# A change to a kernel

A Trainium2 kernel in raw Bass. Each change is traced through the code before it is run; then its result is given, and at the end why.

## The inputs

From the reference program:

~~~python
kernel_name = 'mk_lm_tower_d1_tok_ids768_r4_e81b64'
~~~

The reference program's inputs, by name, type and shape:

~~~text
x: int32 [1, 2048]
L0_tok_emb: float32 [8000, 192]
L0_tok_norm_w: float32 [2, 192]
L0_tok_in_proj_w: float32 [2, 192, 768]
L0_tok_conv_w: float32 [2, 384, 1, 4]
L0_tok_conv_b: float32 [2, 384]
L0_tok_x_proj_w: float32 [2, 384, 44]
L0_tok_dt_proj_w: float32 [2, 12, 384]
L0_tok_dt_proj_b: float32 [2, 384]
L0_tok_A_log: float32 [2, 384, 16]
L0_tok_D: float32 [2, 384]
L0_tok_out_proj_w: float32 [2, 384, 192]
L0_attn_in_w: float32 [192, 768]
L0_attn_conv_w: float32 [384, 1, 4]
L0_attn_conv_b: float32 [384]
L0_attn_xproj_w: float32 [384, 129]
L0_attn_A_log: float32 [384, 64]
L0_attn_dt_bias: float32 [384]
L0_attn_D: float32 [384]
L0_attn_out_w: float32 [384, 192]
L0_ffn_w_router: float32 [4, 192]
L0_ffn_gamma1: float32 [192]
L0_ffn_beta1: float32 [192]
L0_ffn_w1: float32 [1344, 192]
L0_ffn_b1: float32 [1344]
L0_ffn_w2: float32 [384, 960]
L0_ffn_b2: float32 [384]
~~~

## The kernel

This version passes the check below. Parts that the changes do not touch are left out, as marked.

~~~python
from contextlib import ExitStack
import numpy as np
import concourse.bass as bass
from concourse import mybir
F32 = mybir.dt.float32
BF16 = mybir.dt.bfloat16
I32 = mybir.dt.int32
ALU = mybir.AluOpType
ACT = mybir.ActivationFunctionType
AX_X = mybir.AxisListType.X
P = 128
L = 2048
C = 192
V = 8000
CH = C // 2
DI = 2 * C
NJ = DI // P
CK = 512
NC = L // CK
TAPS = 4
TOK_N, TOK_R = 16, 12
ATT_N = 64
BLOCK_N = (TOK_N, TOK_N, ATT_N)
BLOCK_R = (TOK_R, TOK_R, 1)
STEP0 = (0, NC * TOK_N, 2 * NC * TOK_N, 2 * NC * TOK_N + NC * ATT_N)
NB = 3
A_LOG_MAX = 85.0
A_SLOTS, H_SLOTS = 2, 4
LAG = 3
E = 4
WIDTH = [C // 2 ** (E - 1 - e) for e in range(E)]
CAP = L // 2
HEADS, HD = 12, 16
HID = 4 * C
F1 = HID + 3 * C
F2 = HID + C
HG = 4
NG = HEADS // HG
KT = L // P
PARTS = 3
PAIRS = ((0, 0), (0, 1), (1, 0), (1, 1), (0, 2), (2, 0))
KR = len(PAIRS) * HD
SEARCH_BITS, SEARCH_ROUNDS = 5, 6
MAX_RING = 3
def part_stack(t, part, group, lo, hi):
    return t[32 * part:32 * part + 32, group, lo:hi]
def build(nc, x, emb, norm_w, w_in, conv_w, conv_b, x_proj, dt_w, dt_b, a_log, d_skip, w_out, ffn, consts, out):
    with ExitStack() as ctx:
        def sb(name, shape, dt=F32):
            return ctx.enter_context(nc.sbuf_tensor(name, shape, dt))
        def sem(name):
            return ctx.enter_context(nc.semaphore(name))
        bank = ctx.enter_context(nc.psum_tensor("bank", [P, 8, CK], F32))
# ... lines 54 to 70 left out
        state = sb("state", [P, ATT_N, NJ])
# ... lines 72 to 96 left out
        RW = NJ * L
        xr = region[:, 0:NJ * (L + TAPS - 1)].rearrange("p (j t) -> p j t", j=NJ)
        dtu = xr[:, :, TAPS - 1:]
# ... lines 100 to 104 left out
        a_slot = scratch[:, 0:A_SLOTS * NJ * CK].rearrange("p (s j t) -> p s j t", s=A_SLOTS, j=NJ)
        h_slot = scratch[:, A_SLOTS * NJ * CK:].rearrange("p (s j t) -> p s j t", s=H_SLOTS, j=NJ)
        square = scratch[0:CH, 0:2 * L].rearrange("p (i t) -> p i t", i=2)
        rstd = scratch[0:CH, 2 * L:3 * L]
        soft = scratch[:, 0:NJ * L].rearrange("p (j t) -> p j t", j=NJ)
        parts = scratch[:, NJ * L:NJ * L + 3 * L // 2].bitcast(BF16).rearrange("p (s t) -> p s t", s=3)
        dt_low = dtu[0:TOK_R, 0, :]
        left = scratch[:, 0:L]
        tok_rows = scratch[:, 0:L // P * C].rearrange("p (b c) -> p b c", b=L // P)
# ... lines 114 to 127 left out
        def q_cols(c, head, n, at=0):
            return bass.ds(c * (HG * CK) + (head * CK + at), n)
        p_slot = scratch[:, 0:2 * L].rearrange("p (s h t) -> p s h t", s=4, h=2)
        prob_bc = scratch[:, 0:L]
# ... lines 132 to 143 left out
        qk_dram = nc.dram_tensor("qk_parts", (2, HEADS, KR, L), BF16, kind="Internal").ap()
# ... lines 145 to 161 left out
        s_rstd = sem("s_rstd")
        s_norm = sem("s_norm")
        s_inproj = sem("s_inproj")
        s_inproj_out = sem("s_inproj_out")
        s_conv = sem("s_conv")
        s_u = sem("s_u")
        s_bc_rows = sem("s_bc_rows")
        s_split = sem("s_split")
        s_stack = sem("s_stack")
        s_dt_in = sem("s_dt_in")
        s_dt_sb = sem("s_dt_sb")
        s_dt_proj = sem("s_dt_proj")
        s_dt_x = sem("s_dt_x")
        s_u_ln = sem("s_u_ln")
        s_dtu = sem("s_dtu")
        s_a_log = sem("s_a_log")
        s_a_mat = sem("s_a_mat")
        s_a_ready = sem("s_a_ready")
        s_diag = sem("s_diag")
        s_b_bc = sem("s_b_bc")
        s_c_bc = sem("s_c_bc")
        s_b_used = sem("s_b_used")
        s_c_row = sem("s_c_row")
        s_a = sem("s_a")
        s_scan = sem("s_scan")
        s_carry = sem("s_carry")
        s_hc = sem("s_hc")
        s_ysum = sem("s_ysum")
        s_y = sem("s_y")
        s_outproj = sem("s_outproj")
        s_v = sem("s_v")
        s_act = sem("s_act")
        s_fin_t = sem("s_fin_t")
        s_fin = sem("s_fin")
        s_out = sem("s_out")
        s_pool = sem("s_pool")
        f_w_raw = sem("f_w_raw")
        f_ffn_c = sem("f_ffn_c")
        f_ffn_v = sem("f_ffn_v")
        f_w2_sum = sem("f_w2_sum")
        f_w_turn = sem("f_w_turn")
        f_w_turned = sem("f_w_turned")
        f_logit = sem("f_logit")
        f_probs = sem("f_probs")
        f_prob_t = sem("f_prob_t")
        f_prob_bc = sem("f_prob_bc")
# ... lines 208 to 247 left out
        def ck(c):
            return slice(c * CK, (c + 1) * CK)
        def bn(b, rows=P):
            return bank[0:rows, b, :]
        block = ctx.enter_context(nc.Block())
        @block.sync
        def _(sp):
            sp.dma_start(idx_rows[:], x.rearrange("a (b p) -> (a b) p", p=P)).then_inc(s_idx, 16)
            sp.dma_start(ident[:], consts["ident"]).then_inc(s_const, 16)
            sp.dma_start(fold[:], consts["fold"]).then_inc(s_const, 16)
            for t, name in ((width_mask, "width_mask"), (group_ones, "group_ones"), (sum_pick, "sum_pick"),
                            (search_off, "search_off")):
                sp.dma_start(t[:], consts[name]).then_inc(f_ffn_c, 16)
            for i, name in enumerate(("gamma", "beta")):
                sp.dma_start(ffn_rows[2 * i:2 * i + 2, :], ffn[name].rearrange("(i p) -> i p", i=2)).then_inc(s_vec, 16)
            sp.dma_start(ffn_rows[4:8, :], ffn["b2"].rearrange("(i p) -> i p", i=4)).then_inc(s_vec, 16)
            for i in range(2):
                with nc.allow_non_contiguous_dma(reason="768 numbers"):
                    sp.dma_start(w_router_sb[:, i, :], ffn["w_router"][:, i * CH:(i + 1) * CH].rearrange("e p -> p e")).then_inc(f_ffn_c, 16)
            for k in range(2):
                sp.dma_start(norm_rows[2 * k:2 * k + 2, :], norm_w[k].rearrange("(i p) -> i p", i=2)).then_inc(s_vec, 16)
                sp.dma_start(w_dt_sb[:, k, :], dt_w[k]).then_inc(s_small, 16)
            for k in range(NB):
                sp.dma_start(conv_w_sb[:, k], conv_w[k].rearrange("(j p) a b -> p j (a b)", p=P)).then_inc(s_small, 16)
                for i, v in enumerate((conv_b, d_skip, dt_b)):
                    row = (i * NB + k) * NJ
                    sp.dma_start(vec_rows[row:row + NJ, :], v[k].rearrange("(j p) -> j p", p=P)).then_inc(s_vec, 16)
                sp.dma_start(a_sb[k][:], a_log[k].rearrange("(j p) n -> p j n", p=P)).then_inc(s_small, 16)
                sp.dma_start(w_x_sb[k][:], x_proj[k].rearrange("(j p) n -> p j n", p=P)).then_inc(s_small, 16)
                sp.dma_start(w_out_sb[:, k], w_out[k].rearrange("(j p) n -> p j n", p=P)).then_inc(s_small, 16)
            stacked = 0
            for k in range(NB):
                if k:
                    sp.wait_ge(s_inproj, 6 * NC * k)
                sp.dma_start(w_in_sb[:], w_in[k].rearrange("(i p) n -> p i n", i=2)).then_inc(s_win, 16)
                sp.wait_ge(s_split, NC * (k + 1))
                for g in range(max(1, 2 * BLOCK_N[k] // 32)):
                    for part in range(3):
                        sp.dma_start(part_stack(stack, part, g, 0, L),
                                     parts[32 * g:32 * g + 32, part, :]).then_inc(s_stack, 16)
            sp.wait_ge(s_resid, NC * (NB + 1))
            sp.dma_start(w1t[CH:CH + 1, 1, :], ffn["b1"].rearrange("(a f) -> a f", a=1)).then_inc(f_ffn_c, 16)
            sp.dma_start(w1_raw, ffn["w1"].rearrange("(b p) c -> p b c", p=CH)).then_inc(f_w_raw, 16)
            sp.dma_start(w2_raw, ffn["w2"].rearrange("(b p) f -> p b f", p=CH)).then_inc(f_w_raw, 16)
            for tile in range(4):
                side, half = tile // 2, tile % 2
                sp.wait_ge(f_qk_lo, NC * (tile + 1))
                for j, pair in enumerate(PAIRS):
                    sp.dma_start(qk_dram[side, 6 * half:6 * half + 6, HD * j:HD * j + HD, :],
                                 qk_part[:, tile % 2, pair[side], :]).then_inc(f_qk_store[tile], 16)
            def put_maxima(step, c):
                sp.wait_ge(f_mxrow, step + 1)
                for a in range(3):
                    sp.dma_start(q_stack[KR + a:KR + a + 1, q_cols(c, 0, HG * CK)], max_row[:, a, :]).then_inc(f_qrow, 16)
            for g in range(NG):
                with sp.Fori(0, NC) as c:
                    put_maxima(c + g * NC, c)
            for b in range(L // P):
                sp.wait_ge(s_fin, b + 1)
                sp.dma_start(out[0, b * P:(b + 1) * P, :], tok_rows[:, b, :]).then_inc(s_out, 16)
            sp.wait_ge(s_out, 16 * (L // P))
        SMALL_DMAS = 16 * (2 + NB * 4)
        STACKED = [0]
        for k in range(NB):
            STACKED.append(STACKED[-1] + 16 * 3 * max(1, 2 * BLOCK_N[k] // 32))
        def steps(eng, k, emit, c):
            n = BLOCK_N[k]
            emit(0, range(4), True)
            if n > 4:
                halves = [(4, min(n, 32))] + ([(32, n)] if n > 32 else [])
                for lo, hi in halves:
                    with eng.Fori(lo // 4, hi // 4) as turn:
                        emit(turn * 4, range(4), False, lo)
        @block.gpsimd
        def _(pool):
            pool.wait_ge(s_idx_ok, 2)
            for b in range(L // P):
                pool.indirect_dma_start(tok_rows[:, b, :], None, emb,
                                        bass.IndirectOffsetOnAxis(idx[:, b:b + 1], 0)).then_inc(s_rows[b * P // CK], 16)
            for k in range(NB):
                n = BLOCK_N[k]
                for c in range(NC):
                    base = STEP0[k] + c * n
                    with pool.Fori(0, n // 4) as turn:
                        s = turn * 4
                        for i in range(4):
                            pool.wait_ge(s_carry, s + (base + i + 1))
                            pool.wait_ge(s_c_row, s + (base + i + 1))
                            cr = c_row[:, i % 2, :].unsqueeze(1).broadcast_to([P, NJ, CK])
                            pool.tensor_tensor(h_slot[:, i], h_slot[:, i], cr, ALU.mult).then_inc(s_hc, 1)
            pool.wait_ge(f_w_turned, 32)
            pool.memset(v_sb, 0.0).then_inc(f_v_pad, 1)
            pool.wait_ge(f_v_pad, 1)
            pool.memset(v_sb[:, :, :, HD:HD + 1], 1.0).then_inc(f_v_pad, 1)
            for tile in range(4):
                for c in range(NC):
                    pool.wait_ge(f_qk_mid, NC * tile + c + 1)
                    pool.tensor_tensor(qk_part[:, tile % 2, 2, ck(c)], qk_left[:, ck(c)], qk_part[:, tile % 2, 1, ck(c)],
                                       ALU.subtract).then_inc(f_qk_lo, 1)
            for tile in range(4):
                pool.wait_ge(f_qk_store[tile], 16 * len(PAIRS))
            def load_k(g):
                pool.dma_start(k_stack[g % 2][0:KR], qk_dram[1, HG * g:HG * g + HG].rearrange("h r t -> r h t")).then_inc(f_kload[g % 2], 16)
            def load_q(g, c):
                pool.dma_start(q_stack[0:KR, q_cols(c, 0, HG * CK)].rearrange("r (h t) -> r h t", h=HG),
                               qk_dram[0, HG * g:HG * g + HG, :, ck(c)].rearrange("h r t -> r h t")).then_inc(f_qload[c], 16)
            load_k(0)
            for c in range(NC):
                load_q(0, c)
            load_k(1)
            for i in range(2):
                pool.memset(k_stack[i][KR:KR + 3], 1.0).then_inc(f_k_pad, 1)
            for g in range(NG - 1):
                for c in range(NC):
                    pool.wait_ge(f_p, 2 * KT * (NC * g + c + 1) + P0)
                    load_q(g + 1, c)
                if g + 2 < NG:
                    load_k(g + 2)
        @block.scalar
        def _(act):
            def norm_act(r):
                src = xn if r < 4 else yw[0:CH]
                for c in range(NC):
                    if r < 2:
                        act.wait_ge(s_resid, NC * r + (c + 1 if r else NC))
                        src = resid
                    else:
                        act.wait_ge(s_centered, NC * (r - 2) + c + 1)
                    act.activation(square[:, :, ck(c)], src[:, :, ck(c)], ACT.Square).then_inc(s_square, 1)
                for c in range(NC):
                    act.wait_ge(s_inv, NC * r + c + 1)
                    act.activation(rstd[:, ck(c)], rstd[:, ck(c)], ACT.Sqrt).then_inc(s_rstd, 1)
            for k in range(NB):
                n = BLOCK_N[k]
                norm_act(k)
                for m in range(2 * NJ):
                    for c in range(NC):
                        item = m * NC + c
                        act.wait_ge(s_inproj, 6 * NC * k + item + 1)
                        if m < NJ:
                            act.activation(dtu[:, m, ck(c)], bn(item % 8), ACT.Copy).then_inc(s_inproj_out, 1)
                        else:
                            act.activation(gate[:, m - NJ, ck(c)], bn(item % 8), ACT.Silu).then_inc(s_inproj_out, 1)
                for j in range(NJ):
                    act.wait_ge(s_conv, NJ * k + j + 1)
                    act.activation(u[:, j, :], u[:, j, :], ACT.Silu, bias=vec_sb[:, 0, k, j:j + 1]).then_inc(s_u, 1)
                R = BLOCK_R[k]
                for c in range(NC):
                    act.wait_ge(s_dt_in, NC * k + c + 1)
                    act.activation(dt_low[0:R, ck(c)], bn(4 + c, R), ACT.Copy).then_inc(s_dt_sb, 1)
                act.wait_ge(s_a_log, k + 1)
                act.activation(a_sb[k][:], a_sb[k][:], ACT.Exp).then_inc(s_a_mat, 1)
                for j in range(NJ):
                    act.wait_ge(s_dt_x, NC * (NJ * k + j + 1))
                    act.activation(soft[:, j, :], delta[:, j, :], ACT.Abs).then_inc(s_act, 1)
                    act.wait_ge(s_act, 2 * NJ * k + 2 * j + 1)
                    act.activation(soft[:, j, :], soft[:, j, :], ACT.Exp, scale=-1.0).then_inc(s_act, 1)
                act.wait_ge(s_act, 2 * NJ * (k + 1))
                for j in range(NJ):
                    act.activation(dtu[:, j, :], soft[:, j, :], ACT.Ln, bias=1.0).then_inc(s_u_ln, 1)
                act.wait_ge(s_a_ready, k + 1)
                act.wait_ge(s_dtu, NJ * (k + 1))
                for c in range(NC):
                    base = STEP0[k] + c * n
                    def scan_act(s, us, first, lo=0):
                        for i in us:
                            if not first or i >= A_SLOTS or k + c:
                                act.wait_ge(s_scan, s + (base + i + 1 - A_SLOTS))
                            for j in range(NJ):
                                ins = act.activation(a_slot[:, i % 2, j, :], delta[:, j, ck(c)], ACT.Exp,
                                                     scale=a_sb[k][:, j, bass.ds(s + i, 1)])
                            ins.then_inc(s_a, 1)
                            act.wait_ge(s_c_bc, s + (base + i + 1))
                            if not first or i >= 2 or k + c:
                                act.wait_ge(s_hc, s + (base + i - 1))
                            act.activation(c_row[:, i % 2, :], bn(4), ACT.Copy).then_inc(s_c_row, 1)
                    steps(act, k, scan_act, c)
            norm_act(3)
            norm_act(4)
            act.wait_ge(f_logit, 2)
            act.activation(probs[:], probs[:], ACT.Exp).then_inc(f_probs, 1)
            for c in range(NC):
                act.wait_ge(f_prob_t, c + 1)
                act.activation(prob_bc[:, ck(c)], bn(4 + c), ACT.Copy).then_inc(f_prob_bc, 1)
            for tile in range(4):
                scale = HD ** -0.5 if tile < 2 else 1.0
                for c in range(NC):
                    item = tile * NC + c
                    act.wait_ge(f_qk, item + 1)
                    if tile >= 2 and c == 0:
                        act.wait_ge(f_qk_store[tile - 2], 16 * len(PAIRS))
                    act.activation(qk_part[:, tile % 2, 0, ck(c)], bn(item % 8, CH), ACT.Copy, scale=scale).then_inc(f_qk_hi, 1)
                    act.wait_ge(f_qk_left, item + 1)
                    act.activation(qk_part[:, tile % 2, 1, ck(c)], qk_left[:, ck(c)], ACT.Copy).then_inc(f_qk_mid, 1)
            act.wait_ge(f_v_pad, 2)
            for b in range(KT):
                act.wait_ge(f_v, b + 1)
                act.activation(v_sb[:, b, :, 0:HD], bank[:, b % 8, 0:C].rearrange("p (h d) -> p h d", h=HEADS),
                               ACT.Copy).then_inc(f_v_sb, 1)
            def attn_act(step):
                for kt in range(KT):
                    for half in range(2):
                        act.wait_ge(f_st, (step * (2 * KT)) + (2 * kt + half + 1))
                        act.wait_ge(f_pv, step * KT + (kt - 1 + PV0))
                        act.activation(p_slot[:, 2 * (kt % 2) + half], bank[:, 2 * half:2 * half + 2, :],
                                       ACT.Exp).then_inc(f_p, 1)
            for g in range(NG):
                with act.Fori(0, NC) as c:
                    attn_act(c + g * NC)
            for f in range(HID // P):
# ... lines 458 to 467 left out
        def _(dve):
            chain = [0]
            def link(ins):
                chain[0] += 1
                ins.then_inc(s_v, 1)
                dve.wait_ge(s_v, chain[0])
            dve.wait_ge(s_idx, 16)
            link(dve.tensor_scalar(idx_f[:, 0, :], idx_rows[:], 0.0, float(V), ALU.is_lt, ALU.mult))
            link(dve.tensor_tensor(idx_f[:, 1, :], idx_rows[:], idx_f[:, 0, :], ALU.add))
            dve.tensor_scalar(idx_f[:, 0, :], idx_f[:, 1, :], 0.0, float(V - 1), ALU.max, ALU.min).then_inc(s_idx_ok, 1)
            dve.wait_ge(s_turned, 1)
            dve.tensor_copy(idx[:], bank[:, 5, 0:L // P]).then_inc(s_idx_ok, 1)
# ... lines 480 to 485 left out
            dve.wait_ge(s_const, 32)
            dve.tensor_copy(sel[:], fold[0:96, :].unsqueeze(2).broadcast_to([96, 32, P])).then_inc(s_sel, 1)
            for c in range(NC):
                dve.wait_ge(s_rows_t, c + 1)
                dve.tensor_copy(resid[:, :, ck(c)], bank[0:CH, 2 * c:2 * c + 2, :]).then_inc(s_resid, 1)
            dve.wait_ge(s_small, SMALL_DMAS)
            for k in range(NB):
                dve.tensor_scalar(a_sb[k][:], a_sb[k][:], A_LOG_MAX, None, ALU.min).then_inc(s_a_log, 1)
            def norm_dve(r, eps, w, src=resid, xn=xn):
                if r >= 2:
                    for c in range(NC):
                        dve.wait_ge(s_sum, NC * (r - 2) + c + 1)
                        mean = bank[0:CH, c:c + 1, :].broadcast_to([CH, 2, CK])
                        dve.scalar_tensor_tensor(xn[:, :, ck(c)], mean, -1.0 / C, src[:, :, ck(c)],
                                                 ALU.mult, ALU.add).then_inc(s_centered, 1)
                for c in range(NC):
                    dve.wait_ge(s_var, NC * r + c + 1)
                    link(dve.tensor_scalar(rstd[:, ck(c)], bn(4 + c, CH), 1.0 / C, eps, ALU.mult, ALU.add))
                    dve.reciprocal(rstd[:, ck(c)], rstd[:, ck(c)]).then_inc(s_inv, 1)
                for c in range(NC):
                    dve.wait_ge(s_rstd, NC * r + c + 1)
                    for i in range(2):
                        if w is not None:
                            ins = dve.scalar_tensor_tensor(xn[:, i, ck(c)], resid[:, i, ck(c)], w[:, i:i + 1],
                                                           rstd[:, ck(c)], ALU.mult, ALU.mult)
                        else:
                            ins = dve.tensor_tensor(xn[:, i, ck(c)], xn[:, i, ck(c)], rstd[:, ck(c)], ALU.mult)
                    ins.then_inc(s_norm, 1)
            for k in range(NB):
                n, R = BLOCK_N[k], BLOCK_R[k]
                norm_dve(k, 1e-5, norm_sb[:, k] if k < 2 else None)
                for j in range(NJ):
                    dve.wait_ge(s_inproj_out, 6 * NC * k + NC * (j + 1))
                    link(dve.tensor_scalar(u[:, j, :], xr[:, j, 0:L], conv_w_sb[:, k, j, 0:1], None, ALU.mult))
                    for t in range(1, TAPS):
                        ins = dve.scalar_tensor_tensor(u[:, j, :], xr[:, j, t:t + L], conv_w_sb[:, k, j, t:t + 1],
                                                       u[:, j, :], ALU.mult, ALU.add)
                        if t < TAPS - 1:
                            link(ins)
                    ins.then_inc(s_conv, 1)
                G = min(P, 2 * n)
# ... lines 527 to 533 left out
                for j in range(NJ):
                    for c in range(NC):
                        item = j * NC + c
                        dve.wait_ge(s_dt_proj, NJ * NC * k + item + 1)
                        ins = dve.tensor_scalar(delta[:, j, ck(c)], bn(item % 8), vec_sb[:, 2, k, j:j + 1], None, ALU.add)
                        ins.then_inc(s_dt_x, 1)
                dve.wait_ge(s_a_mat, k + 1)
                dve.tensor_scalar(a_sb[k][:], a_sb[k][:], -1.0, None, ALU.mult).then_inc(s_a_ready, 1)
                for j in range(NJ):
                    dve.tensor_scalar(diag[:, j, :], ident[:], vec_sb[:, 1, k, j:j + 1], None, ALU.mult).then_inc(s_diag, 1)
                dve.memset(state[:], 0.0)
                for j in range(NJ):
                    dve.wait_ge(s_u_ln, NJ * k + j + 1)
                    dve.tensor_tensor(dtu[:, j, :], dtu[:, j, :], soft[:, j, :], ALU.add)
                    link(dve.tensor_scalar(soft[:, j, :], soft[:, j, :], 1.0, 1.0, ALU.add, ALU.subtract))
                    link(dve.tensor_tensor(dtu[:, j, :], dtu[:, j, :], soft[:, j, :], ALU.subtract))
                    link(dve.scalar_tensor_tensor(delta[:, j, :], delta[:, j, :], 0.0, dtu[:, j, :], ALU.max, ALU.add))
                    dve.tensor_tensor(dtu[:, j, :], delta[:, j, :], u[:, j, :], ALU.mult).then_inc(s_dtu, 1)
                dve.wait_ge(s_dtu, NJ * (k + 1))
                for c in range(NC):
                    base = STEP0[k] + c * n
                    def scan_dve(s, us, first, lo=0):
                        for i in us:
                            dve.wait_ge(s_b_bc, s + (base + i + 1))
                            if not first or i or k + c:
                                dve.wait_ge(s_carry, s + (base + i))
                            b_row = bank[:, 3:4, :].broadcast_to([P, NJ, CK])
                            dve.tensor_tensor(bank[:, 5:8, :], dtu[:, :, ck(c)], b_row, ALU.mult).then_inc(s_b_used, 1)
                            dve.wait_ge(s_b_used, s + (base + i + 1))
                            dve.wait_ge(s_a, s + (base + i + 1))
                            if not first or k + c:
                                dve.wait_ge(s_ysum, s + (base + i + 1 - H_SLOTS))
                            for j in range(NJ):
                                ins = dve.tensor_tensor_scan(h_slot[:, i, j, :], a_slot[:, i % 2, j, :], bank[:, 5 + j, :],
                                                             state[:, bass.ds(s + i, 1), j:j + 1].rearrange("p a b -> p (a b)"),
                                                             ALU.mult, ALU.add)
                            ins.then_inc(s_scan, 1)
                            dve.wait_ge(s_scan, s + (base + i + 1))
                            dve.tensor_scalar(state[:, bass.ds(s + i, 1), :].rearrange("p a b -> p (a b)"),
                                              h_slot[:, i, :, CK - 1], 1.0, None, ALU.mult).then_inc(s_carry, 1)
                    steps(dve, k, scan_dve, c)
                    dve.wait_ge(s_ysum, base + n)
                    dve.tensor_tensor(gate[:, :, ck(c)], bank[:, 0:3, :], gate[:, :, ck(c)], ALU.mult).then_inc(s_y, 1)
                for c in range(NC):
                    dve.wait_ge(s_outproj, NC * k + c + 1)
                    dve.tensor_tensor(resid[:, :, ck(c)], resid[:, :, ck(c)], bank[0:CH, 2 * c:2 * c + 2, :],
                                      ALU.add).then_inc(s_resid, 1)
            norm_dve(3, 1e-5, None)
            for c in range(NC):
                dve.wait_ge(s_norm, NC * 3 + c + 1)
                dve.tensor_tensor(resid[:, :, ck(c)], resid[:, :, ck(c)], xf[:, :, ck(c)], ALU.add).then_inc(f_zz, 1)
            norm_dve(4, 1e-6, None, src=xf, xn=yw[0:CH])
            dve.wait_ge(s_norm, NC * 5)
            for i in range(2):
                ins = dve.tensor_scalar(yw[0:CH, i, :], yw[0:CH, i, :], ffn_vec[:, 0, i:i + 1], ffn_vec[:, 1, i:i + 1],
                                        ALU.mult, ALU.add)
            link(ins)
            dve.tensor_tensor(b2_sum, b2_sum, ffn_vec[:, 3, :], ALU.add).then_inc(f_ffv, 1)
            dve.wait_ge(f_w_raw, 32)
            dve.memset(w2_pad, 0.0).then_inc(f_pv, PV0)
            dve.memset(max_part[:], 0.0).then_inc(f_p, P0)
            dve.memset(max_q[:], 0.0).then_inc(f_attn, O0)
            link(dve.tensor_tensor(w2_raw[:, 0:2, :], w2_raw[:, 0:2, :], w2_raw[:, 2:4, :], ALU.add))
            for i in range(2):
                ins = dve.tensor_copy(w2_pad[:, i, :, :, 0:HD],
# ... lines 599 to 610 left out
            link(dve.tensor_reduce(psum_e[:], lg, AX_X, ALU.max))
            dve.tensor_tensor(probs[:], lg, psum_e[:].unsqueeze(2).broadcast_to([P, KT, E]), ALU.subtract).then_inc(f_logit, 1)
            dve.wait_ge(f_probs, 1)
            link(dve.tensor_reduce(psum_e[:], probs[:], AX_X, ALU.add))
            link(dve.reciprocal(psum_e[:], psum_e[:]))
            dve.tensor_tensor(prob_wide, probs[:].unsqueeze(3).broadcast_to([P, KT, E, 32]),
                              psum_e[:].unsqueeze(2).unsqueeze(3).broadcast_to([P, KT, E, 32]), ALU.mult).then_inc(f_probs, 1)
            dve.wait_ge(f_ffn_c, 16 * 7)
            link(dve.memset(search_i[:, 0:1], 0))
            dve.wait_ge(f_prob_bc, NC)
            for r in range(SEARCH_ROUNDS):
                link(dve.tensor_tensor(search_i[:, 1:2], search_i[:, 0:1], search_off[:, r:r + 1], ALU.bitwise_or))
                link(dve.tensor_scalar(flag, prob_bc, search_i[:, 1:2].bitcast(F32), 0.0, ALU.is_ge, ALU.add,
                                       accum_out=search[:, 0:1]))
                dve.tensor_scalar(search[:, 1:2], search[:, 0:1], float(CAP), None, ALU.is_ge).then_inc(f_flag, 1)
                dve.wait_ge(f_votes, r + 1)
                link(dve.tensor_scalar(search_i[:, 2:3], bank[:, 0, r:r + 1], 1.0,
                                       float(2 ** (SEARCH_BITS * (SEARCH_ROUNDS - 1 - r))), ALU.subtract, ALU.mult))
                link(dve.tensor_tensor(search_i[:, 0:1], search_i[:, 0:1], search_i[:, 2:3], ALU.bitwise_or))
            least = search_i[:, 0:1].bitcast(F32)
            link(dve.tensor_scalar(chosen, prob_bc, least, 0.0, ALU.is_gt, ALU.add, accum_out=search[:, 2:3]))
            link(dve.tensor_scalar(search[:, 3:4], search[:, 2:3], -1.0, float(CAP), ALU.mult, ALU.add))
            link(dve.tensor_scalar(flag, prob_bc, least, None, ALU.is_equal))
            link(dve.tensor_tensor_scan(prefix, flag, flag, 0.0, ALU.add, ALU.max))
            link(dve.scalar_tensor_tensor(flag, prefix, search[:, 3:4], flag, ALU.is_le, ALU.mult))
            link(dve.tensor_tensor(chosen, chosen, flag, ALU.add))
            dve.tensor_tensor(selgate, chosen, prob_bc, ALU.mult).then_inc(f_chosen, 1)
            for c in range(NC):
                dve.wait_ge(f_share, c + 1)
                dve.tensor_tensor(yw[0:CH, :, ck(c)], yw[0:CH, :, ck(c)], bank[0:CH, 2 * c:2 * c + 2, :], ALU.mult)
                dve.tensor_copy(yw[CH:CH + 1, 1, ck(c)], bank[CH:CH + 1, 2 * c + 1, :]).then_inc(f_yw, 1)
            for tile in range(4):
                scale = HD ** -0.5 if tile < 2 else 1.0
                for c in range(NC):
                    item = tile * NC + c
# ... lines 646 to 648 left out
                    dve.scalar_tensor_tensor(qk_left[:, ck(c)], bn(item % 8, CH), scale, qk_part[:, tile % 2, 0, ck(c)],
                                             ALU.mult, ALU.subtract).then_inc(f_qk_left, 1)
            def max_dve(step):
                for m in range(HG * 4 * 4):
# ... lines 653 to 658 left out
                turned = bank[0:HG * 4, 7, 0:P]
                dve.tensor_scalar(max_row[:, 0, :], turned, -1.0, None, ALU.mult).then_inc(f_ffv, 1)
                dve.wait_ge(f_ffv, step * 3 + 2)
                dve.scalar_tensor_tensor(max_left[:], turned, -1.0, max_row[:, 0, :], ALU.mult, ALU.subtract).then_inc(f_ffv, 1)
                dve.wait_ge(f_ffv, step * 3 + 3)
                dve.tensor_copy(max_row[:, 1, :], max_left[:]).then_inc(f_ffv, 1)
                dve.wait_ge(f_ffv, step * 3 + 4)
                dve.tensor_tensor(max_row[:, 2, :], max_left[:], max_row[:, 1, :], ALU.subtract).then_inc(f_mxrow, 1)
            def take_o(step, g, c):
                dve.wait_ge(f_pv, (step + 1) * KT + PV0)
                dve.tensor_scalar(xa[:, g, bass.ds(c * CK, CK)], bank[:, 4, :], 1.0, None, ALU.mult).then_inc(f_attn, 1)
            max_dve(0)
            for g in range(NG):
# ... lines 672 to 677 left out
            for item in range(NG * NC):
                g, c = item // NC, item % NC
                dve.wait_ge(f_sums, item + 1)
                dve.reciprocal(inv_sb[:, (item % 2) * CK:(item % 2) * CK + CK], bn(item % 8)).then_inc(f_inv, 1)
                dve.wait_ge(f_inv, item + 1)
                dve.tensor_tensor(xa[:, g, ck(c)], xa[:, g, ck(c)], inv_sb[:, (item % 2) * CK:(item % 2) * CK + CK],
                                  ALU.mult).then_inc(f_xa, 1)
            for c in range(NC):
                for i in range(2):
# ... lines 687 to 689 left out
                    link(dve.tensor_tensor(o_sb[:, i, ck(c)], o_sb[:, i, ck(c)], bn(4 + item % 4, CH), ALU.mult))
                    dve.tensor_tensor(resid[:, i, ck(c)], resid[:, i, ck(c)], o_sb[:, i, ck(c)], ALU.add).then_inc(f_zz, 1)
            for b in range(L // P):
                dve.wait_ge(s_fin_t, b + 1)
                dve.tensor_copy(tok_rows[:, b, :], bank[:, b % 8, 0:C]).then_inc(s_fin, 1)
        @block.tensor
        def _(pe):
# ... lines 697 to 704 left out
            for c in range(NC):
                for i in range(2):
                    for t in range(CK // P):
                        b = c * (CK // P) + t
                        if i == 0 and t == 0:
                            pe.wait_ge(s_rows[c], 16 * (CK // P))
                        ins = pe.transpose(bank[0:CH, 2 * c + i, t * P:(t + 1) * P], tok_rows[:, b, i * CH:(i + 1) * CH], ident[:])
                ins.then_inc(s_rows_t, 1)
            pe.wait_ge(s_sel, 2)
            def norm_pe(r, resid=resid):
                if r >= 2:
                    if r < 4:
                        pe.wait_ge(s_resid, NC * (r + 1))
                    else:
                        pe.wait_ge(s_norm, NC * 4)
                    for c in range(NC):
                        for i in range(2):
                            ins = pe.matmul(bn(c, CH), ones[0:CH, 0:CH], resid[:, i, ck(c)], start=i == 0, stop=i == 1)
                        ins.then_inc(s_sum, 1)
                else:
                    pe.wait_ge(s_resid, NC * (r + 1))
                for c in range(NC):
# ... lines 727 to 730 left out
            for k in range(NB):
                n, R = BLOCK_N[k], BLOCK_R[k]
                norm_pe(k)
                pe.wait_ge(s_win, 16 * (k + 1))
# ... lines 735 to 745 left out
                G = min(P, 2 * n)
                cols = (R, 0) if k < 2 else (0, 2 * n)
                pe.wait_ge(s_inproj_out, 6 * NC * (k + 1))
                pe.wait_ge(s_u, NJ * (k + 1))
# ... lines 750 to 760 left out
                for j in range(NJ):
                    for c in range(NC):
                        item = j * NC + c
                        if item >= 8:
                            pe.wait_ge(s_dt_x, NJ * NC * k + item - 7)
                        w = w_dt_sb[:, k, j * P:(j + 1) * P] if k < 2 else ones[0:1, :]
                        pe.matmul(bn(item % 8), w, dt_low[0:R, ck(c)], start=True, stop=True).then_inc(s_dt_proj, 1)
                pe.wait_ge(s_stack, STACKED[k + 1])
                pe.wait_ge(s_diag, NJ * (k + 1))
                pe.wait_ge(s_dt_x, NJ * NC * (k + 1))
                for c in range(NC):
                    base = STEP0[k] + c * n
                    if c:
                        pe.wait_ge(s_y, NC * k + c)
                    for j in range(NJ):
                        pe.matmul(bn(j), diag[:, j, :], u[:, j, ck(c)], start=True, stop=False, skip_group_check=True)
                    def add_up(s, v, last=False):
                        pe.wait_ge(s_hc, s + (base + v + 1))
                        for j in range(NJ):
                            ins = pe.matmul(bn(j), ident[:], h_slot[:, v % H_SLOTS, j, :], start=False, stop=last,
                                            skip_group_check=True)
                        ins.then_inc(s_ysum, 1)
                    def scan_pe(s, us, first, lo=0):
                        for i in us:
                            if n < 32:
                                gb, gc, nb, nc_ = 0, 0, s + i, s + (i + n)
                            else:
                                gb = 0 if first else lo // 32
                                gc, nb, nc_ = gb + 2, s + (i - 32 * gb), s + (i - 32 * gb)
                            if not first or i or k + c:
                                pe.wait_ge(s_b_used, s + (base + i))
                            pe.matmul(bn(3), sel[:, bass.ds(nb, 1), :].rearrange("p a m -> p (a m)"), stack[:, gb, ck(c)],
                                      start=True, stop=True).then_inc(s_b_bc, 1)
                            if not first or i or k + c:
                                pe.wait_ge(s_c_row, s + (base + i))
                            pe.matmul(bn(4), sel[:, bass.ds(nc_, 1), :].rearrange("p a m -> p (a m)"), stack[:, gc, ck(c)],
                                      start=True, stop=True).then_inc(s_c_bc, 1)
                            if not first or i >= LAG:
                                add_up(s, i - LAG)
                    steps(pe, k, scan_pe, c)
                    for v in range(n - LAG, n):
                        add_up(0, v, last=v == n - 1)
                pe.wait_ge(s_y, NC * (k + 1))
                for c in range(NC):
                    for i in range(2):
                        for j in range(NJ):
                            ins = pe.matmul(bn(2 * c + i, CH), w_out_sb[:, k, j, i * CH:(i + 1) * CH], gate[:, j, ck(c)],
                                            start=j == 0, stop=j == NJ - 1)
                    ins.then_inc(s_outproj, 1)
            norm_pe(3)
            norm_pe(4, resid=xf)
            pe.wait_ge(f_w2_sum, 1)
            for b in range(14):
                if b < 8:
                    pe.wait_ge(s_norm, NC * 5)
                else:
                    pe.wait_ge(f_w_turned, b - 7)
                for i in range(2):
                    ins = pe.transpose(bank[0:CH, b % 8, i * CH:(i + 1) * CH], w1_raw[:, b, i * CH:(i + 1) * CH], ident[0:CH, 0:CH])
                ins.then_inc(f_w_turn, 1)
            for b in range(18):
                f, i = b // 2, b % 2
                pe.wait_ge(f_w_turned, 14 + b - 7)
                w = w2_raw[:, i, f * P:(f + 1) * P] if f < HID // P else w2_pad[:, i, f - HID // P].rearrange("p j d -> p (j d)")
                pe.transpose(bank[:, (14 + b) % 8, 0:CH], w, ident[0:CH, 0:CH]).then_inc(f_w_turn, 1)
            pe.wait_ge(f_w_turned, 32)
# ... lines 827 to 838 left out
            for r in range(SEARCH_ROUNDS):
                pe.wait_ge(f_flag, r + 1)
                pe.matmul(bank[:, 0, r:r + 1], group_ones[:], search[:, 1:2], start=True, stop=True).then_inc(f_votes, 1)
            pe.wait_ge(f_chosen, 1)
            for c in range(NC):
                for i in range(2):
                    ins = pe.matmul(bn(2 * c + i, CH + i), width_mask[:, i * CH:(i + 1) * CH + i], chosen[:, ck(c)],
                                    start=True, stop=True)
                ins.then_inc(f_share, 1)
            pe.wait_ge(f_yw, NC)
# ... lines 849 to 866 left out
            def max_pe(step, g, c, item):
                head, qt = item // 4, item % 4
                for r in range(4):
                    m = item * 4 + r
                    if m < MAX_RING:
                        pe.wait_ge(f_mred, step * 64)
                        if m == 2:
                            pe.wait_ge(f_mxrow, step)
                    else:
                        pe.wait_ge(f_mred, step * 64 + (m + 1 - MAX_RING))
                    pe.matmul(bank[:, 5 + m % MAX_RING, :], q_stack[0:KR, q_cols(c, head, P, qt * P)],
                              k_stack[g % 2][0:KR, head, r * CK:(r + 1) * CK], start=True, stop=True).then_inc(f_mscore, 1)
            def max_end(step):
                pe.wait_ge(f_mx, step + 1)
                pe.transpose(bank[0:HG * 4, 7, 0:P], max_q[:], ident[:]).then_inc(f_mxt, 1)
            def values(step, g, kt):
                pe.wait_ge(f_p, step * (2 * KT) + (2 * (kt + 1) + P0))
                if kt == 0:
                    pe.wait_ge(f_attn, step + O0)
                for h in range(HG):
                    ins = pe.matmul(bank[32 * h:32 * h + 32, 4, :], v_sb[:, kt, HG * g + h, :], p_slot[:, 2 * (kt % 2) + h // 2, h % 2, :],
                                    start=kt == 0, stop=kt == KT - 1, tile_position=(0, 32 * h), skip_group_check=True)
                ins.then_inc(f_pv, 1)
# ... lines 890 to 926 left out
            for item in range(NG * NC):
                if item >= 8:
                    pe.wait_ge(f_inv, item - 7)
                pe.matmul(bn(item % 8), sum_pick[:], xa[:, item // NC, ck(item % NC)], start=True, stop=True).then_inc(f_sums, 1)
            pe.wait_ge(f_xa, NG * NC)
            for f in range(HID // P):
# ... lines 933 to 941 left out
            for c in range(NC):
                for i in range(2):
# ... lines 944 to 951 left out
                    pe.matmul(bn(4 + item % 4, CH), width_mask[:, i * CH:(i + 1) * CH], selgate[:, ck(c)],
                              start=True, stop=True).then_inc(f_g, 1)
            pe.wait_ge(f_zz, NC + 2 * NC)
            for b in range(L // P):
# ... lines 956 to 960 left out
_INS = ['x', 'L0_tok_emb', 'L0_tok_norm_w', 'L0_tok_in_proj_w', 'L0_tok_conv_w', 'L0_tok_conv_b', 'L0_tok_x_proj_w',
# ... lines 962 to 965 left out
def shape_constants():
    p = np.arange(P)
    return {
        "ident": np.eye(P, dtype=np.float32),
        "fold": (p[:, None] % 32 == np.arange(32)[None, :]).astype(np.float32),
        "width_mask": ((p[:, None] % 32 == 0) & (np.append(np.arange(C), 0)[None, :] < np.array(WIDTH)[p // 32][:, None])).astype(np.float32),
        "group_ones": (p[:, None] // 32 == p[None, :] // 32).astype(np.float32),
        "sum_pick": (p[:, None] == p[None, :] // 32 * 32 + HD).astype(np.float32),
        "search_off": ((p[:, None] % 32) << (SEARCH_BITS * np.arange(SEARCH_ROUNDS - 1, -1, -1))[None, :]).astype(np.int32),
    }
def kernel(**inputs):
# ... lines 977 to 980 left out
    def give(name, a):
        a = np.ascontiguousarray(a)
        arrays[f"in_{name}"] = a
        return nc.dram_tensor(f"in_{name}", a.shape, mybir.dt.from_np(a.dtype), kind="ExternalInput").ap()
# ... lines 985 to 987 left out
    out = nc.dram_tensor("out_0", (1, L, C), F32, kind="ExternalOutput").ap()
    def per_layer(tok, att):
        return [dram["L0_tok_" + tok][0], dram["L0_tok_" + tok][1], dram["L0_attn_" + att]]
# ... lines 991 to 999 left out
~~~

## The check

Each version is built for the chip and then run in the instruction-level simulator with its race detector on. The run must end, and the outputs must be finite and agree with the reference within bounds. A version can fail by a data race, a semaphore race, a deadlock, NaN or inf, wrong values, a read of memory that it has not written, or a refusal by the build. The simulator fills memory that was never written with NaN and refuses most reads of bytes that still belong to an earlier tile. The race detector takes semaphore waits and drains, with what follows from them, as order. Queue order serves between TensorE's matmuls and transposes, except in the row-tile case below; on another engine it does not order a compute instruction's write after an earlier compute instruction's read, whatever the distance. It also counts as data races, when nothing orders them, two engines on one PSUM bank and 32-partition quadrant, reads included; two matmuls from different row tiles of one tiling mode into one bank and quadrant; and two Pool instructions in which different Q7 cores both read or both write the same 16 partitions, the cores being counted from each operand's start partition. A wait on an engine's compute instruction covers its earlier compute instructions. Most reads of SBUF or PSUM bytes last written under another tensor's name are refused, padding included.

## Change 1, to the kernel above

~~~diff
--- before.py
+++ after.py
@@ -180,10 +180,10 @@
         s_diag = sem("s_diag")
         s_b_bc = sem("s_b_bc")
         s_c_bc = sem("s_c_bc")
-        s_b_used = sem("s_b_used")
+        s_bu = [sem(f"s_bu{j}") for j in range(NJ)]
         s_c_row = sem("s_c_row")
         s_a = sem("s_a")
-        s_scan = sem("s_scan")
+        s_scan = [sem(f"s_scan{j}") for j in range(NJ)]
         s_carry = sem("s_carry")
         s_hc = sem("s_hc")
         s_ysum = sem("s_ysum")
@@ -310,14 +310,12 @@
         STACKED = [0]
         for k in range(NB):
             STACKED.append(STACKED[-1] + 16 * 3 * max(1, 2 * BLOCK_N[k] // 32))
-        def steps(eng, k, emit, c):
-            n = BLOCK_N[k]
-            emit(0, range(4), True)
-            if n > 4:
-                halves = [(4, min(n, 32))] + ([(32, n)] if n > 32 else [])
-                for lo, hi in halves:
-                    with eng.Fori(lo // 4, hi // 4) as turn:
-                        emit(turn * 4, range(4), False, lo)
+        def steps(eng, n, emit):
+            emit(0, 0, "first")
+            for lo, hi in [(4, min(n - 4, 32))] + ([(32, n - 4)] if n > 32 else []):
+                with eng.Fori(lo // 4, hi // 4) as turn:
+                    emit(turn * 4, lo // 32, "")
+            emit(n - 4, (n - 4) // 32, "last")
         @block.gpsimd
         def _(pool):
             pool.wait_ge(s_idx_ok, 2)
@@ -409,19 +407,26 @@
                 act.wait_ge(s_dtu, NJ * (k + 1))
                 for c in range(NC):
                     base = STEP0[k] + c * n
-                    def scan_act(s, us, first, lo=0):
-                        for i in us:
-                            if not first or i >= A_SLOTS or k + c:
-                                act.wait_ge(s_scan, s + (base + i + 1 - A_SLOTS))
+                    def carry(s, v):
+                        act.activation(state[:, bass.ds(s + v, 1), :].rearrange("p a b -> p (a b)"),
+                                       h_slot[:, v % H_SLOTS, :, CK - 1], ACT.Copy).then_inc(s_carry, 1)
+                    def scan_act(s, g, end):
+                        for i in range(4):
+                            if end != "first" or i >= A_SLOTS:
+                                act.wait_ge(s_scan[NJ - 1], s + (base + i + 1 - A_SLOTS))
+                                carry(s, i - A_SLOTS)
                             for j in range(NJ):
                                 ins = act.activation(a_slot[:, i % 2, j, :], delta[:, j, ck(c)], ACT.Exp,
                                                      scale=a_sb[k][:, j, bass.ds(s + i, 1)])
                             ins.then_inc(s_a, 1)
                             act.wait_ge(s_c_bc, s + (base + i + 1))
-                            if not first or i >= 2 or k + c:
+                            if end != "first" or i >= 2 or k + c:
                                 act.wait_ge(s_hc, s + (base + i - 1))
                             act.activation(c_row[:, i % 2, :], bn(4), ACT.Copy).then_inc(s_c_row, 1)
-                    steps(act, k, scan_act, c)
+                    steps(act, n, scan_act)
+                    for v in range(A_SLOTS):
+                        act.wait_ge(s_scan[NJ - 1], base + n - A_SLOTS + v + 1)
+                        carry(n - 4, 4 - A_SLOTS + v)
             norm_act(3)
             norm_act(4)
             act.wait_ge(f_logit, 2)
@@ -552,26 +557,33 @@
                 dve.wait_ge(s_dtu, NJ * (k + 1))
                 for c in range(NC):
                     base = STEP0[k] + c * n
-                    def scan_dve(s, us, first, lo=0):
-                        for i in us:
-                            dve.wait_ge(s_b_bc, s + (base + i + 1))
-                            if not first or i or k + c:
-                                dve.wait_ge(s_carry, s + (base + i))
-                            b_row = bank[:, 3:4, :].broadcast_to([P, NJ, CK])
-                            dve.tensor_tensor(bank[:, 5:8, :], dtu[:, :, ck(c)], b_row, ALU.mult).then_inc(s_b_used, 1)
-                            dve.wait_ge(s_b_used, s + (base + i + 1))
+                    def b_times(s, v, j, started=True):
+                        if j == 0:
+                            dve.wait_ge(s_b_bc, s + (base + v + 1))
+                        if started:
+                            dve.wait_ge(s_scan[j], s + (base + v))
+                        dve.tensor_tensor(bank[:, 5 + j, :], dtu[:, j, ck(c)], bn(3), ALU.mult).then_inc(s_bu[j], 1)
+                    def scan(s, i, j):
+                        dve.wait_ge(s_bu[j], s + (base + i + 1))
+                        dve.tensor_tensor_scan(h_slot[:, i, j, :], a_slot[:, i % 2, j, :], bank[:, 5 + j, :],
+                                               state[:, bass.ds(s + i, 1), j:j + 1].rearrange("p a b -> p (a b)"),
+                                               ALU.mult, ALU.add).then_inc(s_scan[j], 1)
+                    def scan_dve(s, g, end):
+                        for i in range(4):
                             dve.wait_ge(s_a, s + (base + i + 1))
-                            if not first or k + c:
+                            if end != "first" or k + c:
                                 dve.wait_ge(s_ysum, s + (base + i + 1 - H_SLOTS))
-                            for j in range(NJ):
-                                ins = dve.tensor_tensor_scan(h_slot[:, i, j, :], a_slot[:, i % 2, j, :], bank[:, 5 + j, :],
-                                                             state[:, bass.ds(s + i, 1), j:j + 1].rearrange("p a b -> p (a b)"),
-                                                             ALU.mult, ALU.add)
-                            ins.then_inc(s_scan, 1)
-                            dve.wait_ge(s_scan, s + (base + i + 1))
-                            dve.tensor_scalar(state[:, bass.ds(s + i, 1), :].rearrange("p a b -> p (a b)"),
-                                              h_slot[:, i, :, CK - 1], 1.0, None, ALU.mult).then_inc(s_carry, 1)
-                    steps(dve, k, scan_dve, c)
+                            scan(s, i, 0)
+                            b_times(s, i, 2, end != "first" or i or k + c)
+                            scan(s, i, 1)
+                            if end != "last" or i < 3:
+                                b_times(s, i + 1, 0)
+                            scan(s, i, 2)
+                            if end != "last" or i < 3:
+                                b_times(s, i + 1, 1)
+                    b_times(0, 0, 0, k + c)
+                    b_times(0, 0, 1, k + c)
+                    steps(dve, n, scan_dve)
                     dve.wait_ge(s_ysum, base + n)
                     dve.tensor_tensor(gate[:, :, ck(c)], bank[:, 0:3, :], gate[:, :, ck(c)], ALU.mult).then_inc(s_y, 1)
                 for c in range(NC):
@@ -780,24 +792,24 @@
                             ins = pe.matmul(bn(j), ident[:], h_slot[:, v % H_SLOTS, j, :], start=False, stop=last,
                                             skip_group_check=True)
                         ins.then_inc(s_ysum, 1)
-                    def scan_pe(s, us, first, lo=0):
-                        for i in us:
+                    def scan_pe(s, g, end):
+                        for i in range(4):
                             if n < 32:
                                 gb, gc, nb, nc_ = 0, 0, s + i, s + (i + n)
                             else:
-                                gb = 0 if first else lo // 32
+                                gb = g
                                 gc, nb, nc_ = gb + 2, s + (i - 32 * gb), s + (i - 32 * gb)
-                            if not first or i or k + c:
-                                pe.wait_ge(s_b_used, s + (base + i))
+                            if end != "first" or i or k + c:
+                                pe.wait_ge(s_bu[NJ - 1], s + (base + i))
                             pe.matmul(bn(3), sel[:, bass.ds(nb, 1), :].rearrange("p a m -> p (a m)"), stack[:, gb, ck(c)],
                                       start=True, stop=True).then_inc(s_b_bc, 1)
-                            if not first or i or k + c:
+                            if end != "first" or i or k + c:
                                 pe.wait_ge(s_c_row, s + (base + i))
                             pe.matmul(bn(4), sel[:, bass.ds(nc_, 1), :].rearrange("p a m -> p (a m)"), stack[:, gc, ck(c)],
                                       start=True, stop=True).then_inc(s_c_bc, 1)
-                            if not first or i >= LAG:
+                            if end != "first" or i >= LAG:
                                 add_up(s, i - LAG)
-                    steps(pe, k, scan_pe, c)
+                    steps(pe, n, scan_pe)
                     for v in range(n - LAG, n):
                         add_up(0, v, last=v == n - 1)
                 pe.wait_ge(s_y, NC * (k + 1))
~~~

### Trace

1. The diff, hunk by hunk.
 - Semaphores: `s_b_used` becomes `s_bu[0..2]` and `s_scan` becomes `s_scan[0..2]`, a net four more.
 - `steps(eng, n, emit)`: first group of four, one or two `Fori` middles, then an unrolled "last" group; it now passes a stack group `g`.
 - ACT: the new `carry` copies `h_slot[:, v % 4, :, CK-1]` to `state` and increments `s_carry`. It runs two steps late, with two carries after the loop.
 - DVE: B-times is split per j into banks 5, 6, 7 and interleaved with the scans; the carry instruction and the `s_carry` wait are gone.
 - PE: waits on `s_bu[NJ - 1]`, and `gb = g`.

2. `steps` trips. For n=16, `[(4, 12)]` gives `Fori(1, 3)`, s=4, 8, then s=12: 0..15 once each. For n=64, (4,32) gives turns 1..7, (32,60) gives turns 8..14, then s=60 with g=60//32=1. The middle groups get g=0 and g=1, so step 32 uses `nb = s - 32` = 0 with gb=1, gc=3. For n=16, g is not used. Pool's own `Fori(0, n // 4)` still covers all steps. The mapping is right.

3. Carry indices and counts. In the first group `carry(s, i - A_SLOTS)` runs for i=2, 3, so v=0, 1. At s=4, i=0, v=-2: state row 2, slot -2 % 4 = 2, which is step 2's slot. The wait is `s_scan[2] >= 4 + base - 1` = base+3, that is step 2 finished. At s=n-4 the carries reach n-3. The tail runs `carry(n - 4, 2 + v)` for rows n-2 and n-1, with waits base+n-1 and base+n. The chunk total is 2+(n-4)+2 = n, so `s_carry` keeps its meaning. No row index goes negative, since s is at least 4 wherever v<0.

4. Does the carry see all of h and avoid the scan's reading of state? It waits on `s_scan[2]`; scans 0 and 1 of that step are earlier DVE instructions, and the check says that a wait covers earlier ones. The copy of `[P, 3]` fp32 from SBUF to SBUF is legal on ScalarE. Closed.

5. DVE no longer waits on `s_carry`; can a scan in chunk c+1 read an old `state` row? `scan` follows `dve.wait_ge(s_a, s + (base + i + 1))`. All n carries of chunk c precede chunk c+1's first `s_a` increment on ACT, so that wait covers them. For the block's `dve.memset(state[:], 0.0)`: DVE has passed `s_ysum >= base + n`, which follows `s_hc`, in turn following Pool's `s_carry` wait on row n-1. The memset precedes scans through the `link` waits. Closed.

6. Banks 5..7. `b_times(s, v, j)` waits `s_scan[j] >= base + v` (s included), so the scan of step v-1 has read bank 5+j before the overwrite. At step 0 of the first chunk `started` is 0 for all three: j=0, 1 by `k + c`, j=2 by `end != "first" or i or k + c`. Earlier dt_proj reads of those banks were DVE's own, with `link` waits after them. `scan` waits `s_bu[j] >= base + i + 1` before reading. For step i+1, j=0 the wait is `s_scan[0] >= base+i+1`, already issued by `scan(s, i, 0)`. Operands are one SBUF and one PSUM input, inside the one-PSUM-input limit that the Trainium skill's PSUM page gives.

7. Bank 3. PE writes B(i) after `s_bu[2] >= base + i`, meaning `b_times(i-1, 2)` is done; the j=0 and j=1 products of step i-1 were issued before it. DVE waits `s_b_bc >= base+v+1` at j=0, and j=1 and j=2 of that step come later on the queue. B(i+1) cannot replace B(i) while `b_times(i, 2)` is pending. No PE-DVE collision on this bank. Bank 4 keeps its `s_c_row` and `s_c_bc` pair.

8. Could the interleave deadlock? In step i DVE stops before `scan(s, i, 1)`'s successors for B(i+1). PE issues B(i+1) after `b_times(i, 2)`, already queued, after `s_c_row` of i-1, and after add_up(i-3), needing hc(i-3). ACT's step i-1 needs only scan(i-3), c_bc(i-1) and hc(i-3); its carry(i-3) comes first and releases hc(i-3). None needs `scan(i, 2)`. DVE's `s_a` of step i needs scan(i-2), complete, and `s_ysum` needs add_up(i-4), which PE does in its step i-1.

9. End of a chunk. At i=3 of "last" the two lookahead products are skipped, so DVE issues exactly n per j. PE's final add_up n-1 needs hc(n-1), needing carry(n-1), issued in ACT's tail after `s_scan[2] >= base+n`. DVE has issued that scan. The next chunk's `b_times(0, 0, 0, k + c)` comes after `s_y`, which PE needs before its next B(0). No cycle.

10. Slots. ACT rewrites `a_slot[i % 2]` after `s_scan[2]` of i-2. In a "first" group with i<2 there is no such wait, but the previous chunk's tail waited `s_scan[2] >= base + n`; in k=0, c=0 there is no earlier user of the slot as a scan operand, and `s_dtu` covers DVE's reads of `soft`. `h_slot[i]` is rewritten after `s_ysum` of i-4, which follows hc(i-4) and so carry(i-4)'s read. `parts`, under slots 2 and 3, is released by `s_stack` through PE's `s_b_bc`. Pool's in-place product waits on ACT's carry, which itself waited on the scan.

11. After the block, `square` overlaps h slot 0 at scratch 3072..4096. ACT writes it after `s_resid`, which follows `s_outproj`, `s_y`, `s_ysum`, `s_hc` and the carries. Ordered.

12. Semaphore races: each `s_bu[j]` and `s_scan[j]` is raised by DVE only, `s_carry` by ACT only, and the values rise by one. Every printed use of the old names is changed. Left-out lines (norm_pe, attn_pe, max_dve, kernel) belong to other phases; nothing is concluded from them.

13. Weighing: no fault was found. The riskiest new access is ACT's write of `state`, read by a DVE scan one chunk later without an `s_carry` wait; `dve.wait_ge(s_a, s + (base + i + 1))` closes it. The carry is an exact fp32 copy, so values should not move. The forecast is a pass.

Verdict before the run: it passes the check (chance of passing: 90 in 100).

### Result

The version passed the check.

## Why change 1 passed

A near version failed with a data race:

~~~text
RaceCondition: Single-core race (core 0)
WRITE(bank) without proper synchronization with prior op READ(bank) which is DVE instruction #97, but this WRITE is only synchronized with DVE instructions through #96.
Prior Instruction I-5175 : DVE TensorScalarPtr wait:S[s_bu0]>=1 out=[dt.float32@scratch_set+3072:[[9216, 128], [1, 512]]] in=[dt.float32@scratch_set:[[9216, 128], [1, 512]], dt.float32@state_set:[[192, 128], [1, 1]], dt.float32@bank_set+2560:[[4096, 128], [1, 512]]] op0=AluOpType.mult reverse0=False op1=AluOpType.add reverse1=False apply_transpose=False is_tensor_scalar_addr=False is_scalar_tensor_tensor=True is_tensor_tensor_scan=True negate_second_output=False 
[cut]
~~~

From that version to this one (the hunks that bear on the fault; 2 others are left out):

~~~diff
--- before.py
+++ after.py
@@ -184,5 +184,5 @@
         s_c_row = sem("s_c_row")
         s_a = sem("s_a")
-        s_scan = sem("s_scan")
+        s_scan = [sem(f"s_scan{j}") for j in range(NJ)]
         s_carry = sem("s_carry")
         s_hc = sem("s_hc")
@@ -558,9 +558,15 @@
                 for c in range(NC):
                     base = STEP0[k] + c * n
-                    def b_times(s, v, j):
+                    def b_times(s, v, j, started=True):
                         if j == 0:
                             dve.wait_ge(s_b_bc, s + (base + v + 1))
-                        dve.tensor_tensor(bank[:, 5 + j, :], dtu[:, j, ck(c)], bn(3), ALU.mult)\
-                           .then_inc(s_bu[j], 1)
+                        if started:
+                            dve.wait_ge(s_scan[j], s + (base + v))
+                        dve.tensor_tensor(bank[:, 5 + j, :], dtu[:, j, ck(c)], bn(3), ALU.mult).then_inc(s_bu[j], 1)
+                    def scan(s, i, j):
+                        dve.wait_ge(s_bu[j], s + (base + i + 1))
+                        dve.tensor_tensor_scan(h_slot[:, i, j, :], a_slot[:, i % 2, j, :], bank[:, 5 + j, :],
+                                               state[:, bass.ds(s + i, 1), j:j + 1].rearrange("p a b -> p (a b)"),
+                                               ALU.mult, ALU.add).then_inc(s_scan[j], 1)
                     def scan_dve(s, g, end):
                         for i in range(4):
@@ -568,15 +574,14 @@
                             if end != "first" or k + c:
                                 dve.wait_ge(s_ysum, s + (base + i + 1 - H_SLOTS))
-                            for j in range(NJ):
-                                dve.wait_ge(s_bu[j], s + (base + i + 1))
-                                ins = dve.tensor_tensor_scan(h_slot[:, i, j, :], a_slot[:, i % 2, j, :], bank[:, 5 + j, :],
-                                                             state[:, bass.ds(s + i, 1), j:j + 1].rearrange("p a b -> p (a b)"),
-                                                             ALU.mult, ALU.add)
-                                if j == NJ - 1:
-                                    ins.then_inc(s_scan, 1)
-                                if end != "last" or i < 3:
-                                    b_times(s, i + 1, j)
-                    for j in range(NJ):
-                        b_times(0, 0, j)
+                            scan(s, i, 0)
+                            b_times(s, i, 2, end != "first" or i or k + c)
+                            scan(s, i, 1)
+                            if end != "last" or i < 3:
+                                b_times(s, i + 1, 0)
+                            scan(s, i, 2)
+                            if end != "last" or i < 3:
+                                b_times(s, i + 1, 1)
+                    b_times(0, 0, 0, k + c)
+                    b_times(0, 0, 1, k + c)
                     steps(dve, n, scan_dve)
                     dve.wait_ge(s_ysum, base + n)
~~~

The easiest place to break is the reuse of banks 5 to 7 by `b_times`: step v's product overwrites what step v-1's scan reads, both on DVE. `dve.wait_ge(s_scan[j], s + (base + v))` orders it, because `scan` raises `s_scan[j]` once per step and the wait requires the scan of step v-1. In the original kernel `dve.wait_ge(s_scan, s + (base + i + 1))`, issued by DVE right after the scans, already did this work; the later wait on `s_carry` covered it again.

The near version issued `b_times(s, i + 1, j)` right after the scan of the same j, with no such wait. Its message names DVE #97, a scan waiting `s_bu0>=1` and reading `bank_set+2560`: 5 × 512, so bank 5, step 0, j=0. The writer is cut; likely it is `b_times(0, 1, 0)`. Its wait on `s_b_bc` reaches back, through PE's wait on `s_bu[2]`, to `b_times(0, 0, 2)`, issued just before that scan, which fits "only synchronized with DVE instructions through #96".

The deciding rule is the check's: off TensorE, queue order does not order a compute instruction's write after an earlier compute instruction's read. Whether the unguarded pair would go wrong on the chip is not run.

The carry moved to ACT also holds: `dve.wait_ge(s_a, s + (base + i + 1))` covers the previous chunk's carries.

The trace in hindsight. Step 6 decided it: it quotes the `s_scan[j] >= base + v` wait as what lets bank 5+j be overwritten, and that is the wait the near version lacked. Step 13 ranks `state` as the riskiest access; the near run instead showed the bank reuse, already closed in step 6. The recount agrees: n carries per chunk as 2+(n-4)+2, a wait of base+3 for row 2, n products per j, and slots 2 and 3 over `parts` at 6144 to 9216. The result settles, for the simulator, the ordering of the carries and the absence of a deadlock argued in step 8. No step rested on left-out lines. Step 13's exact copy has no skill page behind it; the pass shows agreement within bounds.

To carry over. When a Vector loop is software-pipelined so that the next product overwrites a PSUM bank an earlier scan on the same engine reads, check for a semaphore wait on that scan before the write; under this check queue order does not supply it.
